# A change to a kernel

A Trainium2 kernel in Tile for eight cores. Each change is traced through the code before it is run; then its result is given, and at the end why.

## The reference

~~~python
import numpy as np
import jax
import jax.numpy as jnp
def _softmax(x, axis=-1):
    return jax.nn.softmax(x, axis=axis)
def _gelu(x):
    return jax.nn.gelu(x, approximate=True)
def _silu(x):
    return jax.nn.silu(x)
def _sigmoid(x):
    return jax.nn.sigmoid(x)
def _layernorm(x, axis=-1, eps=1e-05):
    m = jnp.mean(x, axis=axis, keepdims=True)
    v = jnp.var(x, axis=axis, keepdims=True)
    return (x - m) / jnp.sqrt(v + eps)
def _scatter_add(tgt, idx, src, axis=0):
    return tgt.at[idx].add(src)
def _segment_sum(src, seg, n):
    return jax.ops.segment_sum(src, seg, n)
kernel_name = 'mk_xattn_ffn_d1_seqx_r4_3efd0d'
def setup_float32(seed: int=0):
    np.random.seed(seed)
    _w = jnp.asarray
    def _rec_inputs():
        import jax
        import jax.numpy as jnp
        _rk = jax.random.key(0)
        x = -0.0002928 + 1 * jax.random.normal(jax.random.fold_in(_rk, 1), (8, 256, 256), jnp.float32)
        _lenS = 256 - jax.random.randint(jax.random.fold_in(_rk, 7), (8,), 0, max(1, 256 // 4) + 1, jnp.int32)
        _lenS2 = 120 - jax.random.randint(jax.random.fold_in(_rk, 8), (8,), 0, max(1, 120 // 4) + 1, jnp.int32)
        _ctx_1024P = jax.random.normal(jax.random.fold_in(_rk, 11), (8, 16, 256), jnp.float32)
        _ctx_1024c = jax.random.dirichlet(jax.random.fold_in(_rk, 511), 0.3 * jnp.ones((16,), jnp.float32), (8, 120))
        _ctx_1024t = jnp.einsum('bsk,bkd->bsd', _ctx_1024c, _ctx_1024P)
        _ctx_1024t = _ctx_1024t * jax.lax.rsqrt(jnp.mean(jnp.square(_ctx_1024t)) + 1e-12) * 0.953939
        ctx_1024 = -1.39393e-06 + 0.999914 * (_ctx_1024t + 0.3 * jax.random.normal(jax.random.fold_in(_rk, 611), (8, 120, 256), jnp.float32))
        return (x, ctx_1024)
    x, ctx_1024 = _rec_inputs()
    def _L0_xattn_setup():
        import jax, jax.numpy as jnp
        import numpy as np
        H = 16
        D = 64
        key = jax.random.key(0)
        ks = jax.random.split(key, 11)
        b, n, dm = (2, 512, 256)
        s = 1.0 / np.sqrt(dm)
        return {'q': jax.random.normal(ks[0], (b, n, dm), jnp.float32), 'k': jax.random.normal(ks[1], (b, n, dm), jnp.float32), 'v': jax.random.normal(ks[2], (b, n, dm), jnp.float32), 'Wq': jax.random.normal(ks[3], (dm, H * D), jnp.float32) * s, 'bq': jax.random.normal(ks[4], (H * D,), jnp.float32) * 0.01, 'Wk': jax.random.normal(ks[5], (dm, H * D), jnp.float32) * s, 'bk': jax.random.normal(ks[6], (H * D,), jnp.float32) * 0.01, 'Wv': jax.random.normal(ks[7], (dm, H * D), jnp.float32) * s, 'bv': jax.random.normal(ks[8], (H * D,), jnp.float32) * 0.01, 'Wo': jax.random.normal(ks[9], (H * D, dm), jnp.float32) * s, 'bo': jax.random.normal(ks[10], (dm,), jnp.float32) * 0.01}
    _L0_xattn_all = _L0_xattn_setup()
    _L0_xattn_in = {k: v for k, v in _L0_xattn_all.items() if k in ('Wq', 'bq', 'Wk', 'bk', 'Wv', 'bv', 'Wo', 'bo')}
    del _L0_xattn_all
    def _L0_ffn_setup():
        import jax, jax.numpy as jnp
        import numpy as np
        QMAX = 127.0
        def _ste_round(v):
            return v + jax.lax.stop_gradient(jnp.round(v) - v)
        def _act_fake_quant(x, clip_factor):
            scale = jax.nn.sigmoid(clip_factor) * jnp.max(jnp.abs(x)) / QMAX
            return jnp.clip(_ste_round(x / scale), -QMAX - 1.0, QMAX) * scale
        def _weight_fake_quant(w):
            scale = jnp.max(jnp.abs(w), axis=1, keepdims=True) / QMAX
            return jnp.clip(_ste_round(w / scale), -QMAX - 1.0, QMAX) * scale
        key = jax.random.key(0)
        k1, k2, k3, k4 = jax.random.split(key, 4)
        B, S, H, I = (8, 2048, 256, 704)
        return {'x': jax.random.normal(k1, (B, S, H), dtype=jnp.float32), 'clip_x': jnp.full((1,), 4.0, dtype=jnp.float32), 'clip_down': jnp.full((1,), 4.0, dtype=jnp.float32), 'w_gate': jax.random.normal(k2, (I, H), dtype=jnp.float32) * 0.02, 'w_up': jax.random.normal(k3, (I, H), dtype=jnp.float32) * 0.02, 'w_down': jax.random.normal(k4, (H, I), dtype=jnp.float32) * 0.02}
    _L0_ffn_all = _L0_ffn_setup()
    _L0_ffn_in = {k: v for k, v in _L0_ffn_all.items() if k in ('clip_x', 'clip_down', 'w_gate', 'w_up', 'w_down')}
    del _L0_ffn_all
    return {'x': x, 'ctx_1024': ctx_1024, 'L0_xattn_Wq': _L0_xattn_in['Wq'], 'L0_xattn_bq': _L0_xattn_in['bq'], 'L0_xattn_Wk': _L0_xattn_in['Wk'], 'L0_xattn_bk': _L0_xattn_in['bk'], 'L0_xattn_Wv': _L0_xattn_in['Wv'], 'L0_xattn_bv': _L0_xattn_in['bv'], 'L0_xattn_Wo': _L0_xattn_in['Wo'], 'L0_xattn_bo': _L0_xattn_in['bo'], 'L0_ffn_clip_x': _L0_ffn_in['clip_x'], 'L0_ffn_clip_down': _L0_ffn_in['clip_down'], 'L0_ffn_w_gate': _L0_ffn_in['w_gate'], 'L0_ffn_w_up': _L0_ffn_in['w_up'], 'L0_ffn_w_down': _L0_ffn_in['w_down']}
def reference_float32(x, ctx_1024, L0_xattn_Wq, L0_xattn_bq, L0_xattn_Wk, L0_xattn_bk, L0_xattn_Wv, L0_xattn_bv, L0_xattn_Wo, L0_xattn_bo, L0_ffn_clip_x, L0_ffn_clip_down, L0_ffn_w_gate, L0_ffn_w_up, L0_ffn_w_down):
    import jax
    import jax.numpy as jnp
    def _L0_xattn_ref(q, k, v, Wq, bq, Wk, bk, Wv, bv, Wo, bo):
        import jax, jax.numpy as jnp
        import numpy as np
        H = 16
        D = 64
        b, n_q, _ = q.shape
        n_k = k.shape[1]
        qh = (q @ Wq + bq).reshape(b, n_q, H, D)
        kh = (k @ Wk + bk).reshape(b, n_k, H, D)
        vh = (v @ Wv + bv).reshape(b, n_k, H, D)
        scores = jnp.einsum('bnhd,bmhd->bhnm', qh, kh)
        causal = jnp.triu(jnp.ones((n_q, n_k), dtype=bool), k=1)
        scores = jnp.where(causal, -jnp.inf, scores)
        att = jax.nn.softmax(scores / np.sqrt(D).astype(np.float32), axis=-1)
        att_out = jnp.einsum('bhnm,bmhd->bnhd', att, vh).reshape(b, n_q, H * D)
        return att_out @ Wo + bo
    def _L0_ffn_ref(x, clip_x, clip_down, w_gate, w_up, w_down):
        import jax, jax.numpy as jnp
        import numpy as np
        QMAX = 127.0
        def _ste_round(v):
            return v + jax.lax.stop_gradient(jnp.round(v) - v)
        def _act_fake_quant(x, clip_factor):
            scale = jax.nn.sigmoid(clip_factor) * jnp.max(jnp.abs(x)) / QMAX
            return jnp.clip(_ste_round(x / scale), -QMAX - 1.0, QMAX) * scale
        def _weight_fake_quant(w):
            scale = jnp.max(jnp.abs(w), axis=1, keepdims=True) / QMAX
            return jnp.clip(_ste_round(w / scale), -QMAX - 1.0, QMAX) * scale
        xq = _act_fake_quant(x, clip_x[0])
        gate = jnp.einsum('bsh,ih->bsi', xq, _weight_fake_quant(w_gate))
        up = jnp.einsum('bsh,ih->bsi', xq, _weight_fake_quant(w_up))
        h = _act_fake_quant(jax.nn.silu(gate) * up, clip_down[0])
        return jnp.einsum('bsi,hi->bsh', h, _weight_fake_quant(w_down))
    x = x + _L0_xattn_ref(_layernorm(x, axis=-1), ctx_1024, ctx_1024, L0_xattn_Wq, L0_xattn_bq, L0_xattn_Wk, L0_xattn_bk, L0_xattn_Wv, L0_xattn_bv, L0_xattn_Wo, L0_xattn_bo)
    x = x + _L0_ffn_ref(_layernorm(x, axis=-1), L0_ffn_clip_x, L0_ffn_clip_down, L0_ffn_w_gate, L0_ffn_w_up, L0_ffn_w_down)
    return x
_drawn_inputs = setup_float32
def setup_float32(seed=0):
    import zlib
    import numpy as np
    out = dict(_drawn_inputs(seed))
    spreads = {}
    factors = {'L0_xattn_bq': 8.0,
     'L0_xattn_bk': 8.0,
     'L0_xattn_bv': 4.433,
     'L0_xattn_bo': 8.0,
     'L0_ffn_w_gate': 2.881,
     'L0_ffn_w_up': 2.764,
     'L0_ffn_w_down': 2.705}
    for name, (base, spread) in spreads.items():
        noise = np.random.default_rng([zlib.crc32(name.encode()), seed]).standard_normal(out[name].shape)
        drawn = base * np.exp(spread * noise) if base else spread * noise
        out[name] = jnp.asarray(drawn.astype(out[name].dtype))
    for name, factor in factors.items():
        out[name] = (out[name] * factor).astype(out[name].dtype)
    return out
def setup_inputs():
    return {k: jnp.asarray(v).astype(jnp.bfloat16) for k, v in setup_float32(0).items()}
def reference(**inputs):
    out = reference_float32(**{k: v.astype(jnp.float32) for k, v in inputs.items()})
    return jax.tree.map(lambda v: v.astype(jnp.bfloat16), out)
~~~

## The kernel

This version passes the check below.

~~~python
from concourse import bass, mybir
from concourse.replica_groups import get_cc_xor_peer_info
F32 = mybir.dt.float32
BF16 = mybir.dt.bfloat16
FP16 = mybir.dt.float16
ALU = mybir.AluOpType
ACTF = mybir.ActivationFunctionType
AX = mybir.AxisListType
ENG = mybir.EngineType
ALL = ("core_a", "core_b", "hbm")
NEG = -1.0e30
MAGIC = 12582912.0
PIPE = {ENG.PE, ENG.DVE, ENG.Activation, ENG.Pool}
HMAGIC = 1536.0
NQ, NK, DM, NH, HD, NI = 256, 120, 256, 16, 64, 704
NT = 6
GU = 2 * 2 * 88
PAY = GU + NT * 32
ORDER = """
xtr K1 xcp K0 kc1:ACT Q0 kc0:DVE K2 wre wsc wcl Q1 qc0:ACT S10 kc2:ACT S00 qc1:ACT Q2 qc2:ACT M10 M00 S11 D10
S01 M11 T10 M01 S02 E00 D11 S12 C10 M02 V0 E01 M12 E02 D12 Q3 T01 vc0:DVE W1 wc1:DVE qc3:ACT T00 C00:DVE W0
C01:ACT wc0:ACT T11 C11 S03 cx A0 M03 E03 V1 N0 T02 C02:DVE S13 M13 vc1:ACT A1 T03 T12 N1 C12 B0 bc0:DVE B1 A2
C03:ACT D13 A30 N30 bc1:ACT T13 C13 O0 N2 A31 B2 N31 O1 B30 bc30:DVE bc2:ACT B31 bc31:ACT O2 O31 O30
""".split()
def input_shard_spec():
    return {
        "x": (ALL, None, None),
        "ctx_1024": (ALL, None, None),
        "L0_ffn_w_gate": (ALL, None),
        "L0_ffn_w_up": (ALL, None),
        "L0_ffn_w_down": (ALL, None),
    }
def kernel(tc, ins, outs):
    nc = tc.nc
    V, S, G, T = nc.vector, nc.scalar, nc.gpsimd, nc.tensor
    out = outs[0]
    with (
        tc.sbuf_pool(name="sb", bufs=1) as sb,
        tc.sbuf_pool(name="wk", bufs=2) as wk,
        tc.psum_pool(name="ps", bufs=6) as ps,
        tc.psum_pool(name="ps1", bufs=1) as ps1,
    ):
        gath = [sb.tile([128, 8, DM], BF16, name=f"gath{qt}") for qt in range(2)]
        every = sb.tile([128, 8, PAY], FP16, name="every")
        mx1 = sb.tile([1, 8, 1], F32, name="mx1")
        mx2 = sb.tile([1, 8, 1], F32, name="mx2")
        with tc.collective(
            replica_groups=[list(range(8))],
            shared_outs=[gath[0][:], gath[1][:], every[:], mx1[:], mx2[:]],
            sems=5,
        ) as cc:
            body(tc, nc, V, S, G, T, ins, out, sb, wk, ps, ps1, cc, gath, every, mx1, mx2)
def body(tc, nc, V, S, G, T, ins, out, sb, wk, ps, ps1, cc, gath, every, mx1, mx2):
    s_w, s_1, s_2, *s_o = cc.sems
    x = sb.tile([128, 2, DM], BF16, name="x")
    ctx = sb.tile([NK, DM], BF16, name="ctx")
    wq = sb.tile([128, 2, 1024], BF16, name="wq")
    wkk = sb.tile([128, 2, 1024], BF16, name="wkk")
    wv = sb.tile([128, 2, 1024], BF16, name="wv")
    wo = sb.tile([128, 8, DM], BF16, name="wo")
    wgu = sb.tile([88, 2, DM], BF16, name="wgu")
    wd = sb.tile([32, NI], BF16, name="wd")
    bq = sb.tile([1, 1024], BF16, name="bq")
    bv = sb.tile([1, 1024], BF16, name="bv")
    bo = sb.tile([1, DM], BF16, name="bo")
    clip = sb.tile([1, 2], BF16, name="clip")
    def wld(eng, t, src, c0, c1):
        eng.dma_start(
            out=t[:, :, c0:c1],
            in_=src.rearrange("(k p) n -> p k n", p=128)[:, :, c0:c1],
        )
    def row(eng, dst, src):
        eng.dma_start(out=dst, in_=src.rearrange("(a n) -> a n", a=1))
    nc.sync.dma_start(out=x[:], in_=ins["x"][0].rearrange("(t p) d -> p t d", p=128))
    nc.scalar.dma_start(out=ctx[:], in_=ins["ctx_1024"][0])
    nc.sync.dma_start(out=wgu[:, 0, :], in_=ins["L0_ffn_w_gate"][:, :])
    nc.sync.dma_start(out=wgu[:, 1, :], in_=ins["L0_ffn_w_up"][:, :])
    nc.sync.dma_start(out=wd[:], in_=ins["L0_ffn_w_down"][:, :])
    wld(nc.sync, wq, ins["L0_xattn_Wq"], 0, 512)
    wld(nc.scalar, wkk, ins["L0_xattn_Wk"], 0, 512)
    row(nc.sync, bq[:], ins["L0_xattn_bq"])
    wld(nc.scalar, wkk, ins["L0_xattn_Wk"], 512, 1024)
    wld(nc.sync, wq, ins["L0_xattn_Wq"], 512, 1024)
    row(nc.sync, bv[:], ins["L0_xattn_bv"])
    wld(nc.sync, wv, ins["L0_xattn_Wv"], 0, 1024)
    nc.sync.dma_start(out=wo[:], in_=ins["L0_xattn_Wo"].rearrange("(t p) n -> p t n", p=128))
    row(nc.sync, bo[:], ins["L0_xattn_bo"])
    row(nc.sync, clip[:, 0:1], ins["L0_ffn_clip_x"])
    row(nc.sync, clip[:, 1:2], ins["L0_ffn_clip_down"])
    ident = sb.tile([128, 128], BF16, name="ident")
    identf = sb.tile([128, 128], F32, name="identf")
    identh = sb.tile([128, 128], FP16, name="identh")
    mask1 = sb.tile([128, NK], BF16, name="mask1")
    kbd = sb.tile([128, 8, 2, NK], FP16, name="kbd")
    vv = sb.tile([NK, NH, HD + 1], FP16, name="vv")
    onesb = sb.tile([1, 256], BF16, name="onesb")
    eps = sb.tile([128, 1], F32, name="eps")
    hmag = sb.tile([128, 1], F32, name="hmag")
    half = sb.tile([128, 2], F32, name="half")
    nmag = sb.tile([128, 128], FP16, name="nmag")
    warm = sb.tile([128, 512], BF16, name="warm")
    crow = sb.tile([1, 2, 128], F32, name="crow")
    wgt = sb.tile([128, 4, 768], FP16, name="wgt")
    h = sb.tile([128, NT, NQ], FP16, name="h")
    am2 = sb.tile([128, 4], F32, name="am2")
    qd = sb.tile([32, NT * 128], FP16, name="wdq")
    ctxT = sb.tile([128, 2, NK], BF16, name="ctxT")
    xT = sb.tile([128, 2, NQ], FP16, name="xT")
    qT = sb.tile([128, 8, NQ], FP16, name="qT")
    attT = sb.tile([128, 8, NQ], FP16, name="attT")
    with tc.manual_schedule(engines=PIPE):
        V.memset(warm[:], 0.0)
        V.memset(onesb[:], 1.0)
        V.memset(crow[:], 1.0)
        V.memset(vv[:, :, HD : HD + 1], 1.0)
        V.memset(am2[:], 0.0)
        V.memset(hmag[:], HMAGIC)
        V.memset(eps[:], 1e-5)
        V.memset(nmag[:], -HMAGIC)
        G.memset(ident[:], 1.0)
        G.affine_select(ident[:], ident[:], [[-1, 128]], ALU.is_equal, 0.0, base=0, channel_multiplier=1)
        G.memset(half[:], -0.5)
        V.tensor_copy(identh[:], ident[:])
        V.memset(kbd[0:64, :, 1, :], 0.0)
        V.memset(kbd[64:128, :, 0, :], 0.0)
        V.tensor_copy(identf[:], ident[:])
        G.memset(mask1[:], 0.0)
        G.affine_select(mask1[:], mask1[:], [[-1, NK]], ALU.is_ge, NEG, base=0, channel_multiplier=1)
        G.memset(qd[:, 704:768], 0.0)
        V.memset(wgt[:, :, 704:768], 0.0)
        S.preload_act_table(ACTF.Sqrt)
        def keep_warm(n, tag, cols=512):
            p = ps.tile([128, 512], F32, name="pw", tag=tag)
            for i in range(n):
                T.matmul(p[:, 0:cols], warm[:, 0:128], warm[:, 0:cols], start=True, stop=True)
        keep_warm(8, "u")
        def stats(mv, st, xs):
            for t in range(2):
                V.bn_stats(st[:, t, :], xs[t])
            for t in range(2):
                V.bn_aggr(mv[:, t, :], st[:, t, :])
        def rstd(rs, mv, ve):
            G.tensor_scalar(ve[:], mv[:, :, 1], 1e-5, 1.0, ALU.add, ALU.mult)
            G.tensor_tensor(rs[:], ve[:], half[:], ALU.pow)
        st1 = sb.tile([128, 2, 6], F32, name="st1")
        mv1 = sb.tile([128, 2, 2], F32, name="mv1")
        rs1 = sb.tile([128, 2], F32, name="rs1")
        ve1 = sb.tile([128, 2], F32, name="ve1")
        xn = sb.tile([128, 2, DM], FP16, name="xn")
        stats(mv1, st1, [x[:, 0, :], x[:, 1, :]])
        S.activation(ve1[:], mv1[:, :, 1], ACTF.Sqrt, bias=eps[:])
        S.preload_act_table(ACTF.Exp)
        V.reciprocal(rs1[:], ve1[:])
        wsc = {}
        def wstep(src, parts, groups, nm):
            am = sb.tile([parts, groups], F32, name=nm + "am")
            V.tensor_reduce(am[:], src, AX.X, ALU.max, apply_absolute_value=True)
            wsc[nm] = am
        def wstep2(parts, groups, nm):
            am = wsc[nm]
            sc = sb.tile([parts, groups], F32, name=nm + "sc")
            V.tensor_scalar(sc[:], am[:], 1.0 / 127.0, None, ALU.mult)
            iv = sb.tile([parts, groups], F32, name=nm + "iv")
            V.reciprocal(iv[:], sc[:])
            wsc[nm] = sc, iv
        guq = sb.tile([88, 2, DM], FP16, name="guq")
        gut = sb.tile([88, 2, DM], FP16, name="gut")
        wdt = sb.tile([32, NI], FP16, name="wdt")
        def wround():
            iv = wsc["gu"][1]
            for g in range(2):
                G.tensor_scalar(gut[:, g, :], wgu[:, g, :], iv[:, g : g + 1], HMAGIC, ALU.mult, ALU.add)
            G.tensor_scalar(wdt[:], wd[:], wsc["wd"][1][:], HMAGIC, ALU.mult, ALU.add)
        p = ps.tile([128, 2, 128], BF16, name="p", tag="u")
        for k in range(2):
            T.transpose(p[:, k, 0:NK], ctx[:, k * 128 : (k + 1) * 128], ident[0:NK, 0:NK])
        V.tensor_copy(ctxT[:], p[:, :, 0:NK])
        for t in range(2):
            V.tensor_scalar(xn[:, t, :], x[:, t, :], mv1[:, t, 0:1], rs1[:, t : t + 1], ALU.subtract, ALU.mult)
        wstep(wgu[:], 88, 2, "gu")
        wstep2(88, 2, "gu")
        cex = sb.tile([1, 2], F32, name="cex")
        def bank(shape, dt):
            return ps.tile(shape, dt, name="p", tag="u")
        U = {}
        def xtr():
            U["x"] = bank([128, 2, 256], FP16)
            for t in range(2):
                for k in range(2):
                    T.transpose(U["x"][:, k, t * 128 : (t + 1) * 128], xn[:, t, k * 128 : (k + 1) * 128], identh[:])
        def xcp():
            V.tensor_copy(xT[:], U["x"][:])
        def kproj(g):
            n = 4 if g == 2 else 2
            U["K", g] = p = bank([128, n, NK], F32)
            for j in range(n):
                t = 2 * g + j
                for k in range(2):
                    T.matmul(p[:, j, :], wkk[:, k, t * 128 : (t + 1) * 128], ctxT[:, k, :], start=(k == 0), stop=(k == 1))
        def kcopy(g, copy):
            for par in range(2):
                r = slice(64 * par, 64 * par + 64)
                copy(kbd[r, 2 * g : (8 if g == 2 else 2 * g + 2), par, :], U["K", g][r])
        Q = {}
        def qproj(i):
            Q[i] = p = bank([128, 2, NQ], F32)
            for j in range(2):
                c = slice((2 * i + j) * 128, (2 * i + j + 1) * 128)
                T.matmul(p[:, j, :], bq[:, c], onesb[:], start=True, stop=False)
                for k in range(2):
                    T.matmul(p[:, j, :], wq[:, k, c], xT[:, k, :], start=False, stop=(k == 1))
        def qcopy(i, eng):
            if eng is S:
                S.activation(qT[:, 2 * i : 2 * i + 2, :], Q[i][:], ACTF.Copy, scale=0.125)
            else:
                V.tensor_scalar(qT[:, 2 * i : 2 * i + 2, :], Q[i][:], 0.125, None, ALU.mult)
        def vproj(g):
            U["V", g] = p = bank([NK, 512], F32)
            T.matmul(p[:], onesb[:, 0:NK], bv[:, g * 512 : (g + 1) * 512], start=True, stop=False)
            for k in range(2):
                T.matmul(p[:], ctxT[:, k, :], wv[:, k, g * 512 : (g + 1) * 512], start=False, stop=(k == 1))
        def vcopy(g, copy):
            copy(vv[:, 8 * g : 8 * g + 8, 0:HD], U["V", g][:].rearrange("p (h d) -> p h d", d=HD))
        ST, NM, P, TP, pT, PV, an, AT = {}, {}, {}, {}, {}, {}, {}, {}
        for g in range(4):
            NM[g] = sb.tile([128, 2, 4], F32, name=f"negm{g}")
            pT[g] = wk.tile([NK, 4, NQ], FP16, name="pT")
            an[g] = wk.tile([128, 2, 4, HD], FP16, name="an")
        def scores(qt, g):
            ST[qt, g] = p = bank([128, 4, NK], F32)
            if qt == 0:
                T.matmul(p[:], ident[:], mask1[:].unsqueeze(1).broadcast_to([128, 4, NK]), start=True, stop=False)
            for j in range(2):
                T.matmul(p[:, 2 * j : 2 * j + 2, :], qT[:, 2 * g + j, qt * 128 : (qt + 1) * 128],
                         kbd[:, 2 * g + j, :, :], start=(qt == 1), stop=(qt == 1 or j == 1))
        def rowmax(qt, g):
            V.tensor_reduce(NM[g][:, qt, :], ST[qt, g][:], AX.X, ALU.max, negate=True)
        def shift(qt, g):
            P[qt, g] = wk.tile([128, 4, NK], FP16, name=f"P{qt}")
            V.tensor_tensor(P[qt, g][:], ST[qt, g][:], NM[g][:, qt, :].unsqueeze(2).broadcast_to([128, 4, NK]), ALU.add)
        def shift_exp(qt, g):
            P[qt, g] = wk.tile([128, 4, NK], FP16, name=f"P{qt}")
            for j in range(4):
                S.activation(P[qt, g][:, j, :], ST[qt, g][:, j, :], ACTF.Exp, bias=NM[g][:, qt, j : j + 1])
        def trans(qt, g):
            TP[qt, g] = p = bank([NK, 4, 128], FP16)
            for j in range(4):
                T.transpose(p[:, j, :], P[qt, g][:, j, :], identh[:])
        def tcopy(qt, g, copy):
            copy(pT[g][:, :, qt * 128 : (qt + 1) * 128], TP[qt, g][:])
        def texp(qt, g):
            S.activation(pT[g][:, :, qt * 128 : (qt + 1) * 128], TP[qt, g][:], ACTF.Exp)
        def attend(g, qts):
            if len(qts) == 2:
                PV[g] = ps1.tile([128, 2, 512], F32, name="pav")[:, :, 0:260]
            else:
                PV[g, qts[0]] = bank([128, 1, 260], F32)[:]
            for a, qt in enumerate(qts):
                p = PV[g] if len(qts) == 2 else PV[g, qt]
                for j in range(4):
                    T.matmul(p[:, a, j * 65 : j * 65 + 65], pT[g][:, j, qt * 128 : (qt + 1) * 128],
                             vv[:, 4 * g + j, :], start=True, stop=True)
        def norm(g, qts):
            n = len(qts)
            p = (PV[g] if n == 2 else PV[g, qts[0]]).rearrange("p a (h d) -> p a h d", d=65)
            rc = wk.tile([128, n, 4, 1], F32, name=f"rc{n}")
            V.reciprocal(rc[:], p[:, :, :, 64:65])
            V.tensor_tensor(an[g][:, qts[0] : qts[0] + n], p[:, :, :, 0:64], rc[:].broadcast_to([128, n, 4, HD]), ALU.mult)
        def atrans(g, qts):
            av = an[g][:].rearrange("p a h d -> p a (h d)")
            AT[g, qts[0]] = p = bank([128, 2, len(qts) * 128], FP16)
            for a, qt in enumerate(qts):
                for t in range(2):
                    T.transpose(p[:, t, a * 128 : (a + 1) * 128], av[:, qt, t * 128 : (t + 1) * 128], identh[:])
        def acopy(g, qts, copy):
            copy(attT[:, 2 * g : 2 * g + 2, qts[0] * 128 : (qts[-1] + 1) * 128], AT[g, qts[0]][:])
        py = []
        def oproj(g, qts):
            if g == 0:
                for qt in range(2):
                    py.append(bank([128, DM], F32))
                    T.matmul(py[qt][:], ident[:], x[:, qt, :], start=True, stop=False)
                    T.matmul(py[qt][:], onesb[:, 0:128], bo[:], start=False, stop=False)
            for qt in qts:
                for t in range(2 * g, 2 * g + 2):
                    T.matmul(py[qt][:], attT[:, t, qt * 128 : (qt + 1) * 128], wo[:, t, :], start=False, stop=(t == 7))
        def wclamp():
            V.tensor_scalar(gut[:], gut[:], HMAGIC + 127.0, HMAGIC - 128.0, ALU.min, ALU.max)
            V.tensor_scalar(wdt[:], wdt[:], HMAGIC + 127.0, HMAGIC - 128.0, ALU.min, ALU.max)
        def wscale():
            sc = wsc["gu"][0]
            for g in range(2):
                G.tensor_scalar(guq[:, g, :], gut[:, g, :], -HMAGIC, sc[:, g : g + 1], ALU.add, ALU.mult)
            sc = wsc["wd"][0]
            tv = wdt[:].rearrange("p (r i) -> p r i", i=88)
            G.tensor_scalar(
                qd[:, 0:640].rearrange("p (t r j) -> p t r j", r=8, j=16),
                tv[:, :, 0:80].rearrange("p r (t j) -> p t r j", j=16),
                -HMAGIC, sc[:, 0:1], ALU.add, ALU.mult,
            )
            G.tensor_scalar(
                qd[:, 640:704].rearrange("p (r j) -> p r j", j=8), tv[:, :, 80:88],
                -HMAGIC, sc[:, 0:1], ALU.add, ALU.mult,
            )
        pay = sb.tile([128, PAY], FP16, name="pay")
        def wtrans(i):
            if i == 0:
                U["W", 0] = p = bank([128, 4, 88], FP16)
                for k in range(2):
                    for g in range(2):
                        T.transpose(p[:, 2 * k + g, :], guq[:, g, k * 128 : (k + 1) * 128], identh[0:88, 0:88])
            else:
                U["W", 1] = p = bank([128, NT, 32], FP16)
                for t in range(NT):
                    T.transpose(p[:, t, :], qd[:, t * 128 : (t + 1) * 128], identh[0:32, 0:32])
        sent = []
        def wcopy(i, copy):
            c = pay[:, GU:PAY] if i else pay[:, 0:GU]
            copy(c.rearrange("p (a b) -> p a b", b=32 if i else 88), U["W", i][:])
            sent.append(i)
            if len(sent) == 2:
                inc = cc.remote_dma_broadcast_einops(every[:], pay[:], remote_sem=s_w, repeat="R p f -> S p R f")
                cc.wait_inc(s_w, inc, acquire=[every[:]])
        def crows():
            S.activation(cex[:], clip[:], ACTF.Exp, scale=-1.0)
            V.tensor_scalar(cex[:], cex[:], 1.0, 127.0, ALU.add, ALU.mult)
            V.reciprocal(cex[:], cex[:])
            for j in range(2):
                V.tensor_scalar(crow[:, j, :], crow[:, j, :], cex[:, j : j + 1], None, ALU.mult)
        def regroup():
            for a in range(4):
                src = every[:, :, 88 * a : 88 * a + 88]
                G.tensor_copy(wgt[:, a, 0:640].rearrange("p (t r j) -> p t r j", r=8, j=16),
                              src[:, :, 0:80].rearrange("p r (t j) -> p t r j", j=16))
                G.tensor_copy(wgt[:, a, 640:704].rearrange("p (r j) -> p r j", j=8), src[:, :, 80:88])
        B = (0, 1)
        by_exp = {w[1:] for w in ORDER if w[0] == "E"}
        for word in ORDER:
            name, _, e = word.partition(":")
            copy = S.copy if e == "ACT" else V.tensor_copy
            kind, n = name.rstrip("0123456789"), [int(c) for c in name if c.isdigit()]
            if kind == "xtr":
                xtr()
            elif kind == "xcp":
                xcp()
            elif kind == "wre":
                wstep(wd[:].rearrange("p (a n) -> p a n", a=1), 32, 1, "wd")
            elif kind == "wsc":
                wstep2(32, 1, "wd")
                wround()
            elif kind == "K":
                kproj(n[0])
            elif kind == "kc":
                kcopy(n[0], copy)
            elif kind == "Q":
                qproj(n[0])
            elif kind == "qc":
                qcopy(n[0], S if e == "ACT" else V)
            elif kind == "V":
                vproj(n[0])
            elif kind == "vc":
                vcopy(n[0], copy)
            elif kind == "S":
                scores(*n)
            elif kind == "M":
                rowmax(*n)
            elif kind == "D":
                shift(*n)
            elif kind == "E":
                shift_exp(*n)
            elif kind == "T":
                trans(*n)
            elif kind == "C":
                if name[1:] in by_exp:
                    tcopy(*n, copy)
                else:
                    texp(*n)
            elif kind in ("A", "N", "B", "bc", "O"):
                qts = n[1:] or B
                if kind == "A":
                    attend(n[0], qts)
                elif kind == "N":
                    norm(n[0], qts)
                elif kind == "B":
                    atrans(n[0], qts)
                elif kind == "bc":
                    acopy(n[0], qts, copy)
                else:
                    oproj(n[0], qts)
            elif kind == "wcl":
                wclamp()
                wscale()
            elif kind == "W":
                wtrans(n[0])
            elif kind == "wc":
                wcopy(n[0], copy)
            elif kind == "cx":
                crows()
        regroup()
        S.preload_act_table(ACTF.Silu)
        st2 = sb.tile([128, 2, 6], F32, name="st2")
        mv2 = sb.tile([128, 2, 2], F32, name="mv2")
        rs2 = sb.tile([128, 2], F32, name="rs2")
        ve2 = sb.tile([128, 2], F32, name="ve2")
        yc = sb.tile([128, 2, DM], F32, name="yc")
        xn2 = sb.tile([128, 2, DM], F32, name="xn2")
        x2 = sb.tile([128, 2, DM], F32, name="x2")
        ay = sb.tile([128, 2], F32, name="ay")
        am1 = sb.tile([128, 1], F32, name="am1")
        stats(mv2, st2, [py[0][:], py[1][:]])
        rstd(rs2, mv2, ve2)
        nm2 = sb.tile([128, 1], F32, name="nm2")
        V.tensor_scalar(nm2[:], mv2[:, 1, 0:1], -1.0, None, ALU.mult)
        S.activation(yc[:, 1, :], py[1][:], ACTF.Identity, bias=nm2[:])
        V.tensor_scalar(yc[:, 0, :], py[0][:], mv2[:, 0, 0:1], None, ALU.subtract)
        for t in range(2):
            V.tensor_reduce(ay[:, t : t + 1], yc[:, t, :], AX.X, ALU.max, apply_absolute_value=True)
        V.tensor_tensor(ay[:], ay[:], rs2[:], ALU.mult)
        V.tensor_tensor(am1[:], ay[:, 0:1], ay[:, 1:2], ALU.max)
        def send_max(col, mx, sem, nm, tag):
            p = ps.tile([1, 128], F32, name="p", tag=tag)
            T.transpose(p[:], col, identf[:])
            am = sb.tile([1, 1], F32, name=nm + "am")
            V.tensor_reduce(am[:], p[:], AX.X, ALU.max)
            inc = cc.remote_dma_broadcast_einops(mx[:], am[:], remote_sem=sem, repeat="R p f -> S p R f")
            cc.wait_inc(sem, inc, acquire=[mx[:]])
        def global_scale(mx, j, nm):
            p = ps.tile([128, 8], F32, name="p", tag="u")
            T.matmul(p[:], crow[:, j, :], mx[:].rearrange("p r f -> p (r f)"), start=True, stop=True)
            s = sb.tile([128, 1], F32, name=nm + "s")
            V.tensor_reduce(s[:], p[:], AX.X, ALU.max)
            iv = sb.tile([128, 1], F32, name=nm + "iv")
            V.reciprocal(iv[:], s[:])
            return s, iv
        px = [ps.tile([128, NQ], F32, name="p", tag="u") for k in range(2)]
        send_max(am1[:], mx1, s_1, "q1", "u")
        for t in range(2):
            S.activation(xn2[:, t, :], yc[:, t, :], ACTF.Copy, scale=rs2[:, t : t + 1])
            for k in range(2):
                T.transpose(px[k][:, t * 128 : (t + 1) * 128], xn2[:, t, k * 128 : (k + 1) * 128], identf[:])
        for t in range(2):
            S.copy(x2[:, t, :], py[t][:])
        keep_warm(3, "u", 256)
        sx, ivx = global_scale(mx1, 0, "q1")
        keep_warm(7, "u", 256)
        xq = sb.tile([128, 2, NQ], BF16, name="xq")
        xqt = sb.tile([128, 2, NQ], FP16, name="xqt")
        S.activation(xqt[:, 1, :], px[1][:], ACTF.Identity, scale=ivx[:], bias=hmag[:])
        V.tensor_scalar(xqt[:, 0, :], px[0][:], ivx[:], HMAGIC, ALU.mult, ALU.add)
        for k in range(2):
            V.tensor_scalar(xqt[:, k, :], xqt[:, k, :], HMAGIC + 127.0, HMAGIC - 128.0, ALU.min, ALU.max)
        for k in range(2):
            V.tensor_scalar(xq[:, k, :], xqt[:, k, :], HMAGIC, None, ALU.subtract)
        def wcols(k, gu, t):
            return wgt[:, 2 * k + gu, 128 * t : 128 * t + 128]
        chunks = ((0, 1), (2, 3), (4,), (5,))
        for i, ts in enumerate(chunks):
            w = len(ts)
            pg = bank([128, w, NQ], F32)
            pu = bank([128, w, NQ], F32)
            for gu, pp in ((0, pg), (1, pu)):
                for j, t in enumerate(ts):
                    for k in range(2):
                        T.matmul(pp[:, j, :], wcols(k, gu, t), xq[:, k, :], start=(k == 0), stop=(k == 1))
            sil = wk.tile([128, 2, NQ], FP16, name="sil")[:, 0:w, :]
            S.activation(sil, pg[:], ACTF.Silu, scale=sx[:])
            hh = h[:, ts[0] : ts[0] + w, :]
            if i == 1:
                up = wk.tile([128, 2, NQ], FP16, name="up")
                S.activation(up[:], pu[:], ACTF.Copy, scale=sx[:])
                V.tensor_tensor(hh, up[:], sil, ALU.mult)
            else:
                V.scalar_tensor_tensor(hh, pu[:], sx[:], sil, ALU.mult, ALU.mult)
            V.tensor_reduce(am2[:, i : i + 1], hh.rearrange("p a b -> p (a b)"), AX.X, ALU.max,
                            apply_absolute_value=True)
        keep_warm(8, "u", 256)
        amx = sb.tile([128, 1], F32, name="amx")
        V.tensor_reduce(amx[:], am2[:], AX.X, ALU.max)
        send_max(amx[:], mx2, s_2, "q2", "u")
        wdc = [every[:, :, GU + 32 * t : GU + 32 * t + 32] for t in range(NT)]
        pd = [bank([128, DM], F32) for qt in range(2)]
        pdv = [p[:].rearrange("p (r j) -> p r j", j=32) for p in pd]
        def recenter(ts):
            for t in ts:
                for qt in range(2):
                    T.matmul(pdv[qt], nmag[:], wdc[t], start=(t == 0), stop=False)
        recenter((0, 1, 2))
        sh, ivh = global_scale(mx2, 1, "q2")
        recenter((3, 4, 5))
        keep_warm(3, "u", 256)
        hqt = sb.tile([128, NT, NQ], FP16, name="hqt")
        S.activation(hqt[:, 2:4, :], h[:, 2:4, :], ACTF.Identity, scale=ivh[:], bias=hmag[:])
        S.activation(hqt[:, 4, :], h[:, 4, :], ACTF.Identity, scale=ivh[:], bias=hmag[:])
        G.tensor_scalar(hqt[:, 5, :], h[:, 5, :], ivh[:], HMAGIC, ALU.mult, ALU.add)
        for t in (0, 1):
            V.tensor_scalar(hqt[:, t, :], h[:, t, :], ivh[:], HMAGIC, ALU.mult, ALU.add)
        for c in (slice(0, 1), slice(1, 2), slice(2, 4), slice(5, 6), slice(4, 5)):
            V.tensor_scalar(hqt[:, c, :], hqt[:, c, :], HMAGIC + 127.0, HMAGIC - 128.0, ALU.min, ALU.max)
        fin = sb.tile([128, 2, DM], BF16, name="fin")
        for ts in ((0, 1, 2, 3), (5, 4)):
            for qt in range(2):
                for t in ts:
                    T.matmul(pdv[qt], hqt[:, t, qt * 128 : (qt + 1) * 128], wdc[t],
                             start=False, stop=(t == 4))
        for qt in range(2):
            V.scalar_tensor_tensor(fin[:, qt, :], pd[qt][:], sh[:], x2[:, qt, :], ALU.mult, ALU.add)
    def store(eng, r0, r1, qt, src):
        eng.dma_start(out=out[r0:r1, qt * 128 : (qt + 1) * 128, :].rearrange("r p d -> p r d"), in_=src)
    for arm in tc.SwitchCoreId([ENG.Pool, ENG.SP], n=128):
        rank = arm.logical % 8
        if rank == 0:
            n = 0
            for r in range(1, 8):
                n += get_cc_xor_peer_info(arm.logical ^ r, r, node_id_4=arm.node_id_4).peer_dma_mask.bit_count()
            for qt in range(2):
                store(nc.sync, 0, 1, qt, fin[:, qt : qt + 1, :])
            for qt in range(2):
                cc.wait_inc(s_o[qt], n, acquire=[gath[qt][:]])
                store(nc.sync, 1, 8, qt, gath[qt][:, 1:8, :])
        else:
            peer = get_cc_xor_peer_info(arm.logical, rank, node_id_4=arm.node_id_4)
            for qt in range(2):
                cc.remote_dma(gath[qt][:, rank, :], fin[:, qt, :], remote_sem=s_o[qt], pid=peer.peer_pid,
                              routing_id=peer.peer_routing_id, dma_engine_mask=peer.peer_dma_mask)
~~~

## The check

Each version is built for the chip and then run in the instruction-level simulator with its race detector on. The run must end, and the outputs must be finite and agree with the reference within bounds. A version can fail by a data race, a semaphore race, a deadlock, NaN or inf, wrong values, a read of memory that it has not written, or a refusal by the build. The simulator fills memory that was never written with NaN and refuses most reads of bytes that still belong to an earlier tile. Tile gives a tile its slot at its first write; tiles of one tag take their slots in the order in which the code first writes them, while other ready work may be reordered; a deadlock over slots is found when the kernel is built. The race detector takes semaphore waits and drains, with what follows from them, as order. Queue order serves between TensorE's matmuls and transposes, except in the row-tile case below; on another engine it does not order a compute instruction's write after an earlier compute instruction's read, whatever the distance. It also counts as data races, when nothing orders them, two engines on one PSUM bank and 32-partition quadrant, reads included; two matmuls from different row tiles of one tiling mode into one bank and quadrant; and two Pool instructions in which different Q7 cores both read or both write the same 16 partitions, the cores being counted from each operand's start partition. A wait on an engine's compute instruction covers its earlier compute instructions. Most reads of SBUF or PSUM bytes last written under another tensor's name are refused, padding included.

## Change 1, to the kernel above

~~~diff
--- before.py
+++ after.py
@@ -17,10 +17,10 @@
 GU = 2 * 2 * 88
 PAY = GU + NT * 32
 ORDER = """
-xtr K1 xcp K0 kc1:ACT Q0 kc0:DVE K2 wre wsc wcl Q1 qc0:ACT S10 kc2:ACT S00 qc1:ACT Q2 qc2:ACT M10 M00 S11 D10
-S01 M11 T10 M01 S02 E00 D11 S12 C10 M02 V0 E01 M12 E02 D12 Q3 T01 vc0:DVE W1 wc1:DVE qc3:ACT T00 C00:DVE W0
-C01:ACT wc0:ACT T11 C11 S03 cx A0 M03 E03 V1 N0 T02 C02:DVE S13 M13 vc1:ACT A1 T03 T12 N1 C12 B0 bc0:DVE B1 A2
-C03:ACT D13 A30 N30 bc1:ACT T13 C13 O0 N2 A31 B2 N31 O1 B30 bc30:DVE bc2:ACT B31 bc31:ACT O2 O31 O30
+xtr gre K1 kc1:ACT xcp K0 Q0 kc0:DVE Q1 qc0:ACT S00 qc1:ACT gsc wre wsc K2 M00 kc2:ACT S10 M10 S11 S01 M11 Q2
+M01 E00 T00 qc2:ACT S02 D10 E01 T10 D11 C00:DVE S12 M02 Q3 M12 C10 E02 V0 wcl W0 T02 D12 W1 qc3:ACT vc0:DVE
+wc1:ACT S13 M13 T11 A0 D13 wc0:ACT C02:ACT S03 N0 C11 T01 C01:ACT V1 vc1:ACT M03 A1 E03 T13 cx B0 N1 T12 C12
+T03 B1 C03:DVE bc1:DVE A2 N2 A30 C13 A31 bc0:ACT O0 N31 B2 O1 N30 bc2:DVE B30 bc30:DVE B31 bc31:ACT O2 O30 O31
 """.split()
 def input_shard_spec():
     return {
@@ -175,10 +175,9 @@
         for k in range(2):
             T.transpose(p[:, k, 0:NK], ctx[:, k * 128 : (k + 1) * 128], ident[0:NK, 0:NK])
         V.tensor_copy(ctxT[:], p[:, :, 0:NK])
+        keep_warm(3, "u", 256)
         for t in range(2):
             V.tensor_scalar(xn[:, t, :], x[:, t, :], mv1[:, t, 0:1], rs1[:, t : t + 1], ALU.subtract, ALU.mult)
-        wstep(wgu[:], 88, 2, "gu")
-        wstep2(88, 2, "gu")
         cex = sb.tile([1, 2], F32, name="cex")
         def bank(shape, dt):
             return ps.tile(shape, dt, name="p", tag="u")
@@ -345,6 +344,10 @@
                 xcp()
             elif kind == "wre":
                 wstep(wd[:].rearrange("p (a n) -> p a n", a=1), 32, 1, "wd")
+            elif kind == "gre":
+                wstep(wgu[:], 88, 2, "gu")
+            elif kind == "gsc":
+                wstep2(88, 2, "gu")
             elif kind == "wsc":
                 wstep2(32, 1, "wd")
                 wround()
~~~

### Trace

1. Hunks in order.
   - `ORDER` is rewritten. It touches the issue order on PE, DVE and Activation, the six one-bank slots of tag "u", the single two-bank `pav`, and the two-slot tags `pT`, `P0`, `P1`, `an`, `rc1`, `rc2`. Some copies move engine (`bc0` to ACT, `bc1`, `bc2` and `C03` to DVE).
   - `keep_warm(3, "u", 256)` is added after the `ctxT` copy: one more tag "u" tile.
   - `wstep(wgu...)` and `wstep2(88, 2, "gu")` leave the straight code.
   - Words `gre` and `gsc` now call them.

2. Are all words still present, and do they parse? The new list has S, M, T and C for all eight (qt, g) pairs, D10 to D13, E00 to E03, K0 to K2 with kc, Q0 to Q3 with qc, V0/V1 with vc, W0/W1 with wc, A0 A1 A2 A30 A31, the same five for N, B, bc and O, plus cx, wre, wsc, wcl, gre and gsc. No word occurs twice. `name.rstrip("0123456789")` leaves "gre" and "gsc" whole. `by_exp` is {00, 01, 02, 03}, so C0x are plain copies and C1x go to `texp`, which matches the shifted values that D1x write.

3. Weight statistics: does a reader precede its writer? `gre` sets `wsc["gu"] = am`; `gsc` replaces it by `(sc, iv)`. `wround`, called by `wsc`, reads `wsc["gu"][1]`. The order is gre, ..., gsc, wre, wsc, so it is a tuple by then. `wsc["wd"]` comes from wre, then from `wstep2(32, 1, "wd")` ahead of `wround()`. `wcl` follows, then W0 and W1. Pool keeps its sequence wround, wscale, regroup, all on operands that start at partition 0, so the Q7 cores split them alike.

4. The added `keep_warm`: `warm` is memset over 512 columns, and the matmul reads 128 and 256 of them. The tile [128, 512] F32 is one bank, nobody reads it, and its accessors are three PE instructions. Legal, and its slot is free before later words need it.

5. Tag "u" slots: does any first write find six live tiles whose release comes later in the code? Running the list:
   - xtr {x}; K1 gives 2; kc1 and xcp give 0; K0, Q0 give 2; kc0; Q1 gives 2; qc0; S00 gives 2; qc1 gives 1.
   - K2 gives 2, kc2 gives 1, S10 2, S11 3, S01 4, Q2 5. E00 frees S00: 4. T00 gives 5. qc2 gives 4, S02 gives 5. D10 and E01 give 3.
   - T10 gives 4; D11 and C00 give 2; S12 3; Q3 4; C10 and E02 give {S12, Q3}; V0 3; W0 4; T02 5; D12 4; W1 5; qc3, vc0, wc1 give {W0, T02}.
   - S13 3, T11 4, D13 3, wc0 2, C02 1, S03 2, C11 1, T01 2, C01 1, V1 2, vc1 1, E03 0.
   - T13 1, B0 2, T12 3, C12 2, T03 3, B1 4, C03 and bc1 give {TP13, AT0}. A30 3, C13 2, A31 3, bc0 2, O0 adds two: 4. N31 3, B2 4, N30 and bc2 give {py0, py1}; B30 and B31 each reach 3.
   
   The peak is five, so a slot is always freed by instructions earlier in program order. No cycle through "u". After the loop `py` alone is live, and the code after the loop is not in the diff.

6. `pav` has one slot. A0, N0, A1, N1, A2, N2 occur in that order, so each A waits on an N already queued.

7. `pT` has two slots, and the order of first writes has changed: C00 (pT0), C02 (pT2), C11 (pT1), C03 (pT3). Could pT1 wait on pT2, which needs A2 far later? C11 is the third first write. pT0 is released by A0, and A0 precedes C02 and C11 in the list. A0 needs C00, C10 and vc0, all earlier. C03 is the fourth: pT1 is released by A1, which precedes it. A1 needs C11, C01 and N0, all earlier. Slots go by first write, not by the `tile()` loop, so the changed order is served.

8. `P1`: D10, D11, D12, D13 are the writes. D12 needs T10, which is ahead of it; D13 needs T11, which sits before A0 and D13. T12 and T13 come later with both tiles still held. `P0`: E02 needs T00 (earlier); E03 needs T02 or T01 (T01 just before C01), both earlier. T02 issuing before T01 reads P02 in the other slot; no overwrite.

9. `an`: first writes are N0, N1, N2, N31. N2 needs B0, ahead of it. N31 needs B1, ahead of it. N30 then writes the other qt half of `an[3]`; B30 and B31 each read one half that is written by then. `rc1` and `rc2` are written and read on DVE inside one word, with two slots each.

10. Operand readiness on the score side. S00 reads qT 0:2 (qc0) and kbd 0:2 (kc0); S10 the same. S11 and S01 need qc1 and kc1, both early. S02 and S12 need qc2, which stands just before S02, and kc2, which fills 4:8. S13 and S03 need qc3; qc3 precedes S13. The zero halves of `kbd` are memset before the loop. K1 before xcp uses only `ctxT` and `wkk`.

11. Output side. A2 needs heads 8 to 11, written by vc1; C02 and C12 precede it. A30 needs C03, A31 needs C13; both precede. O0 needs bc0, O1 bc1, O2 bc2, O30 bc30, O31 bc31: each copy stands before its O. `start=True` is in O0 for both `py`, and t==7 is last in O30 and O31. Each `py` has a bank of its own, so no other first_mm clears its bits, which the Trainium skill's PSUM page says happens per bank and quadrant.

12. Engine legality: `bc1`, `bc2`, `C03` on DVE and `bc0` on ACT read FP16 from PSUM and write FP16 SBUF. The PSUM page allows reads of any dtype from both engines, and only narrow writes are limited. PSUM transposes have even run lengths (128, 120, 88, 32). Copy and Exp stay within the table preloaded as Exp; Silu is preloaded after the loop.

13. Semaphores: `sent` is [1, 0], so the broadcast comes after wc0, with `pay` wholly written. wsc, wcl and W0 wait only on earlier work, and every core runs the same list. `s_w` still has one increment set and one wait. Which queue carries that wait is not printed, but the reader of `every` in the loop's wake, `regroup()`, still follows it.

14. Weighing. Every reader has its writer earlier in the one list, and every tag finds a released slot. The riskiest new access is C11 writing pT1 into the slot that pT0 held, closed by A0 standing ahead of it. The change reorders independent work and leaves the arithmetic alone. The forecast is a pass.

Verdict before the run: it passes the check (chance of passing: 91 in 100).

### Result

The version passed the check.

## Why change 1 passed

A near version produced NaN or inf:

~~~text
concourse.bass_interp.WorkerFailure: Worker process crashed during simulation: 1 (exit code 1), 2 (exit code 1), 3 (exit code 1), 4 (exit code 1), 5 (exit code 1), 6 (exit code 1), 7 (exit code 1), 8 (exit code 1)
Worker 1 raised bass_rust.NonfiniteError: p_342 has 28560 nonfinite elements, 46.484375%
(The other workers' errors are in this exception's `raised`, and on stderr.)
~~~

From that version to this one:

~~~diff
--- before.py
+++ after.py
@@ -18,8 +18,8 @@
 PAY = GU + NT * 32
 ORDER = """
-K1 wre xtr K0 kc1:ACT xcp wsc kc0:ACT Q0 Q2 qc0:ACT wcl S10 qc2:ACT K2 M10 S00 D10 kc2:ACT Q1 M00 W1 S12 D00
-T10 qc1:ACT wc1:DVE W0 M12 T00 C10 D12 S01 wc0:ACT C00 S11 M01 T12 M11 S02 C12 D01 V0 M02 T01 vc0:ACT D11 Q3
-C01 A0 D02 qc3:ACT T11 cx S13 C11 N0 S03 M13 T02 A1 C02 M03 B0 D13 bc0:ACT V1 T13 vc1:ACT N1 B1 C13 D03 A2
-bc1:DVE T03 A31 N2 C03 O0 N31 A30 B2 N30 B31 bc2:ACT O1 bc31:DVE B30 O2 bc30:DVE O30 O31
+xtr gre K1 kc1:ACT xcp K0 Q0 kc0:DVE Q1 qc0:ACT S00 qc1:ACT gsc wre wsc K2 M00 kc2:ACT S10 M10 S11 S01 M11 Q2
+M01 E00 T00 qc2:ACT S02 D10 E01 T10 D11 C00:DVE S12 M02 Q3 M12 C10 E02 V0 wcl W0 T02 D12 W1 qc3:ACT vc0:DVE
+wc1:ACT S13 M13 T11 A0 D13 wc0:ACT C02:ACT S03 N0 C11 T01 C01:ACT V1 vc1:ACT M03 A1 E03 T13 cx B0 N1 T12 C12
+T03 B1 C03:DVE bc1:DVE A2 N2 A30 C13 A31 bc0:ACT O0 N31 B2 O1 N30 bc2:DVE B30 bc30:DVE B31 bc31:ACT O2 O30 O31
 """.split()
 def input_shard_spec():
@@ -176,8 +176,7 @@
             T.transpose(p[:, k, 0:NK], ctx[:, k * 128 : (k + 1) * 128], ident[0:NK, 0:NK])
         V.tensor_copy(ctxT[:], p[:, :, 0:NK])
+        keep_warm(3, "u", 256)
         for t in range(2):
             V.tensor_scalar(xn[:, t, :], x[:, t, :], mv1[:, t, 0:1], rs1[:, t : t + 1], ALU.subtract, ALU.mult)
-        wstep(wgu[:], 88, 2, "gu")
-        wstep2(88, 2, "gu")
         cex = sb.tile([1, 2], F32, name="cex")
         def bank(shape, dt):
@@ -346,4 +345,8 @@
             elif kind == "wre":
                 wstep(wd[:].rearrange("p (a n) -> p a n", a=1), 32, 1, "wd")
+            elif kind == "gre":
+                wstep(wgu[:], 88, 2, "gu")
+            elif kind == "gsc":
+                wstep2(88, 2, "gu")
             elif kind == "wsc":
                 wstep2(32, 1, "wd")
~~~

The place that could most easily have broken is the masked half, qt = 0. `scores` adds `mask1`, whose masked entries are `NEG = -1.0e30`, finite in the F32 bank. The `D` path, `shift`, writes score plus `NM` into a `FP16` tile. There -1e30 is out of range and becomes -inf, which `trans` carries into a PSUM bank named `p`. The `E` path, `shift_exp`, applies `Exp` with the bias straight from the F32 bank and writes only the exponential, 0 where masked, into FP16.

The new `ORDER`, like the one that change 1 replaces, has E00 to E03 for qt = 0 and D10 to D13 for qt = 1, where no mask is added and rows 128 to 255 see all 120 keys. `by_exp` then makes each C0x a plain copy.

The near version's removed lines hold D00 to D03 and no E word. Its message fits exactly: 28560 / 0.46484375 = 61440 = 120 × 4 × 128, the shape of a `trans` bank, and the masked entries number 4 × (119 × 120 / 2) = 28560. Which group's bank it was is not named. A `scores` bank has as many entries, but there the mask stays finite in F32; only the qt = 0 `trans` banks, written by T00 to T03, carry it in FP16. The rule comes from the code's shapes and dtypes and from the message's nonfinite test. The chip's result with -inf there is not run.

The trace in hindsight. The forecast was right, on order and slots. Recounting step 5 gives its peak of five; steps 7 to 9 hold too: A0 precedes C11, A1 precedes C03, T11 precedes D13. Step 1's list of copies that move engine is incomplete, and step 12 repeats the gap: `wc1` and `C02` also go from DVE to ACT. Both read FP16 from PSUM and write FP16 to SBUF, so step 12's argument covers them.

The numerical risk went untested. Step 2 noted that by_exp is {00, 01, 02, 03} and D1x go to `texp`, yet never asked what a masked -1e30 becomes in FP16. Step 14 therefore named C11 as riskiest, not the E0x words.

Step 13 is false in "Which queue carries that wait is not printed": `cc.wait_inc` here executes nothing and sits on no queue; it makes later accesses of `every` wait for the count. Its doubt is settled by that fact, not by the pass.

To carry over. When an order list chooses between computing paths, check each word's path against its data's range: here masked scores of -1e30 may reach FP16 only after the exponential.
